# A change to a kernel

A Trainium2 kernel in raw Bass. Each change is traced through the code before it is run; then its result is given, and at the end why.

## The inputs

From the reference program:

~~~python
kernel_name = 'mk_macaron_d1_jaxref_r8_382a0a'
~~~

The reference program's inputs, by name, type and shape:

~~~text
L0_attn_x: float32 [1, 1024, 256]
L0_attn_Wq: float32 [256, 256]
L0_attn_Wk: float32 [256, 64]
L0_attn_Wv: float32 [256, 64]
L0_attn_Wo: float32 [256, 256]
L0_attn_bo: float32 [256]
L0_ffn_router_weight: float32 [8, 256]
L0_ffn_e_score_correction_bias: float32 [8]
L0_ffn_gate_w: float32 [8, 176, 256]
L0_ffn_up_w: float32 [8, 176, 256]
L0_ffn_down_w: float32 [8, 256, 176]
L0_ffn_shared_gate_w: float32 [352, 256]
L0_ffn_shared_up_w: float32 [352, 256]
L0_ffn_shared_down_w: float32 [256, 352]
~~~

## The kernel

This version passes the check below. Parts that the changes do not touch are left out, as marked.

~~~python
from contextlib import ExitStack
import concourse.bass as bass
from concourse import mybir
F32 = mybir.dt.float32
F32R = mybir.dt.float32r
BF16 = mybir.dt.bfloat16
I32 = mybir.dt.int32
ALU = mybir.AluOpType
ACT = mybir.ActivationFunctionType
AX_X = mybir.AxisListType.X
P = 128
T = 1024
TT = T // P
H = 256
HC = H // P
E = 8
NG = 4
I_MOE = 176
I_SHARED = 352
SH_BLOCKS = -(-I_SHARED // P)
RT_BLOCKS = E * I_MOE // P
BLOCKS = SH_BLOCKS + RT_BLOCKS
HALF = 512
STEPS = 2 * BLOCKS
LAST = BLOCKS - 2
GU = 4 * P
WB = GU + H
SCALE = 2.5
EPS = 1e-5
HEADS = 16
KV = 4
QG = HEADS // KV
D = 16
UNITS = TT * KV
QK_SCALE = 0.25
NEG = -1e30
GR = 2 * D
C_WQ = 0
C_WK = C_WQ + HC * QG * P
C_WV = C_WK + HC * P
C_WO = C_WV + HC * KV * D
C_RW = C_WO + QG * H
C_END = C_RW + HC * E
def macaron_kernel(nc, x_in, w_blocks, w_small, row_kind, router_bias, out_bias, out):
    with ExitStack() as ctx:
        def sb(name, shape, dt=F32, stack=ctx):
            return stack.enter_context(nc.sbuf_tensor(name, shape, dt))
        def sem(name):
            return ctx.enter_context(nc.semaphore(name))
        psum = ctx.enter_context(nc.psum_tensor("psum", [P, 8, 512], F32))
        bank = [psum[:, i, :] for i in range(8)]
        x = sb("x", [P, TT, H])
        xh = sb("xh", [P, HC, T], F32R)
# ... lines 54 to 61 left out
        zeros = sb("zeros", [P, 512], BF16)
# ... lines 63 to 66 left out
        kinds = sb("kinds", [P, 2])
        rbias = sb("rbias", [P, E])
        obias = sb("obias", [P, H])
        bst = sb("bst", [P, TT, 6])
        mv = sb("mv", [P, TT, 2])
        ve = sb("ve", [P, TT])
        lnv = sb("lnv", [P, TT])
        rs = sb("rs", [P, TT])
        nt = sb("nt", [P, 2, TT])
# ... lines 76 to 87 left out
            qs = sb("qs", [P, QG, T], F32R, attn_stack)
            qh = sb("qh", [P, 2, HALF], F32R, attn_stack)
            qb = sb("qb", [P, 2, HALF], F32, attn_stack)
# ... lines 91 to 95 left out
            vf = sb("vf", [P, TT + 1, KV, D], F32, attn_stack)
            vd = sb("vd", [P, TT, KV, D], F32, attn_stack)
            vc = sb("vc", [P, TT + 1, KV, GR], F32R, attn_stack)
            vdc = sb("vdc", [P, TT, KV, GR], F32R, attn_stack)
# ... lines 100 to 114 left out
        cw_dram = nc.dram_tensor("cw_dram", (TT * E, P), F32, kind="Internal").ap()
        s_x = [sem(f"s_x{k}") for k in range(2)]
        s_w = [sem(f"s_w{k}") for k in range(3)]
        s_small = sem("s_small")
        s_router = sem("s_router")
        s_rh = sem("s_rh")
        s_rl = sem("s_rl")
        s_const = sem("s_const")
        s_pool = sem("s_pool")
        s_ah = sem("s_ah")
        s_al = sem("s_al")
        s_dve = sem("s_dve")
        s_ve = sem("s_ve")
        s_ln = sem("s_ln")
        s_rs = sem("s_rs")
        s_xn = sem("s_xn")
        s_xt = sem("s_xt")
        s_xh = sem("s_xh")
        s_xl = sem("s_xl")
        s_lp = sem("s_lp")
# ... lines 135 to 153 left out
        s_down = sem("s_down")
        s_fin = sem("s_fin")
        s_xb = sem("s_xb")
        s_kp = sem("s_kp")
        s_kh = sem("s_kh")
        s_kl = sem("s_kl")
        s_vp = sem("s_vp")
        s_v = sem("s_v")
        s_qp = sem("s_qp")
        s_qh = sem("s_qh")
        s_qb = sem("s_qb")
        s_qs = sem("s_qs")
        s_pads = sem("s_pads")
        s_ring = [sem(f"s_ring{k}") for k in range(2)]
        s_qk = sem("s_qk")
        s_sel = sem("s_sel")
        s_nm = sem("s_nm")
        s_exp = sem("s_exp")
# ... lines 172 to 175 left out
        s_vz = sem("s_vz")
        s_vd = sem("s_vd")
        s_vch = sem("s_vch")
        s_vcl = sem("s_vcl")
        s_vr = [sem(f"s_vr{k}") for k in range(2)]
# ... lines 181 to 191 left out
        PAIRS = TT // 2
        block = ctx.enter_context(nc.Block())
        def small_part(k):
            return slice(k * C_RW // 3, (k + 1) * C_RW // 3)
# ... lines 196 to 199 left out
        def diagonal(v, k):
            return v[:, k, :].rearrange("p (g n) -> p g n", g=KV)[:, :, 0:GR]
# ... lines 202 to 209 left out
        def stage_of(b):
            return (b > 0) + (b > 4)
        N_CWB = [sum(len(expert_runs(b)) for b in range(RT_BLOCKS) if stage_of(b) == k) for k in range(3)]
        @block.sync
        def _(sp):
            x_tiles = x_in.rearrange("a (t p) h -> p (a t) h", p=P)
            sp.dma_start(x[:, 0:4, :], x_tiles[:, 0:4, :]).then_inc(s_x[0], 16)
            sp.dma_start(wraw[:, 0, :], w_blocks[:, 0, :]).then_inc(s_w[0], 16)
            sp.dma_start(x[:, 4:8, :], x_tiles[:, 4:8, :]).then_inc(s_x[1], 16)
            sp.dma_start(wraw[:, 1, :], w_blocks[:, 1, :]).then_inc(s_w[1], 16)
            sp.dma_start(wsm[:, C_RW:C_END], w_small[:, C_RW:C_END]).then_inc(s_router, 16)
            sp.dma_start(kinds[:], row_kind).then_inc(s_const, 16)
            sp.dma_start(rbias[:], router_bias.partition_broadcast(P)).then_inc(s_const, 16)
            sp.dma_start(obias[:], out_bias.partition_broadcast(P)).then_inc(s_const, 16)
            sp.dma_start(wsm[:, 0:C_RW], w_small[:, 0:C_RW]).then_inc(s_small, 16)
            for b in range(2, BLOCKS, 3):
                sp.dma_start(wraw[:, b:b + 3, :], w_blocks[:, b:b + 3, :]).then_inc(s_w[2], 16)
            def combine_weights(f):
                sp.wait_ge(s_cwc, f + 1)
                sp.dma_start(cw_dram, cwt[:]).then_inc(s_cwd, 16)
                sp.wait_ge(s_cwd, 16 * (f + 1))
                rows = cw_dram.rearrange("(e t) p -> e (t p)", e=E)
                for b in range(RT_BLOCKS):
                    if f == 0 and b == RT_BLOCKS - 3:
                        sp.wait_ge(s_al, 3)
                    for at, n, e in expert_runs(b):
                        sp.dma_start(cwb[at:at + n, b + 1, :], rows[e, :].partition_broadcast(n)).then_inc(s_cwb[stage_of(b)], 16)
            def to_places(i, k, first=False):
                if not first:
                    sp.wait_ge(s_qs, 2 * QG)
                    sp.wait_ge(s_kl, 2)
                    sp.wait_ge(s_qk, 4 * i - 4)
                alone = isinstance(i, int) and i == 0
                a = P if alone else 0
                w = slice(0, P) if alone else bass.ds(i * P - P, 2 * P)
                sp.dma_start(qring[:, k, :].rearrange("p (h q) -> p h q", h=QG).bitcast(F32), qs[:, :, bass.ds(i * P, P)].bitcast(F32)).then_inc(s_ring[k], 16)
                sp.dma_start(khring[:, k, a:2 * P].bitcast(F32), kh[:, w].bitcast(F32)).then_inc(s_ring[k], 16)
                sp.dma_start(klring[:, k, a:2 * P].bitcast(F32), kl[:, w].bitcast(F32)).then_inc(s_ring[k], 16)
                if not first:
                    sp.wait_ge(s_vcl, 4)
                    sp.wait_ge(s_av, 4 * i - 4)
                for dst, src in ((vprev, vc), (vdiff, vdc)):
                    v = src[:, bass.ds(i, 1), :, :].rearrange("p a g w -> p (a g) w")
                    sp.dma_start(diagonal(dst, k).bitcast(F32), v.bitcast(F32)).then_inc(s_vr[k], 16)
            combine_weights(0)
            sp.wait_ge(s_qs, QG)
            sp.wait_ge(s_kl, 1)
            sp.wait_ge(s_vcl, 2)
            to_places(0, 0, True)
            to_places(1, 1, True)
            with sp.Fori(1, TT // 2) as j:
                for k in range(2):
                    to_places(2 * j + k, k)
            combine_weights(1)
            out_tiles = out.rearrange("a (t p) h -> p (a t) h", p=P)
            for b in range(PAIRS):
                sp.wait_ge(s_fin, PAIRS + b + 1)
                sp.dma_start(out_tiles[:, 2 * b:2 * b + 2, :], x[:, 2 * b:2 * b + 2, :]).then_inc(s_out, 16)
            sp.wait_ge(s_out, 16 * PAIRS)
        @block.gpsimd
        def _(pool):
            pool.memset(ident[:], 0.0).then_inc(s_pool, 1)
            pool.memset(zeros[:], 0.0)
            pool.memset(negs[:, 0:P], 1.0 / 32)
            pool.memset(negs[:, P:2 * P], NEG)
            pool.memset(tie4[:], 1.0).then_inc(s_pool, 1)
            pool.memset(tie8[:], 1.0).then_inc(s_pool, 1)
            pool.wait_ge(s_pool, 3)
            pool.affine_select(out=ident[:], in_=ident[:], compare_op=ALU.not_equal, fill=1.0, base=0,
# ... lines 279 to 301 left out
            def low_parts(f):
                n = BLOCKS * f + 1
                low_gate_up(2, 0, n + 2)
                with pool.Fori(1, LAST // 2) as j:
                    for k in range(2):
                        low_gate_up(2 * j + k + 1, 1 - k, n + 2 * j + k + 1)
                        low_down(2 * j + k, k, n + 2 * j + k)
                low_gate_up(LAST + 1, 1, n + LAST + 1)
                low_down(LAST, 0, n + LAST)
                low_down(LAST + 1, 1, n + LAST + 1)
# ... lines 312 to 321 left out
            pool.memset(vf[:, 0, :, :], 0.0)
            pool.memset(vc[:, 0, :, :].bitcast(F32), 0.0).then_inc(s_vz, 1)
            pool.wait_ge(s_vz, 1)
            for h in range(2):
                a, z = h * TT // 2, (h + 1) * TT // 2
                pool.wait_ge(s_v, h + 1)
                pool.tensor_tensor(vd[:, a:z], vf[:, a + 1:z + 1, :, :], vf[:, a:z, :, :], ALU.subtract).then_inc(s_vd, 1)
                pool.wait_ge(s_vch, 2 * h + 1)
                pool.tensor_tensor(vc[:, a + 1:z + 1, :, D:GR], vf[:, a + 1:z + 1, :, :],
                                   vc[:, a + 1:z + 1, :, 0:D].bitcast(F32), ALU.subtract).then_inc(s_vcl, 1)
                pool.wait_ge(s_vch, 2 * h + 2)
                pool.tensor_tensor(vdc[:, a:z, :, D:GR], vd[:, a:z], vdc[:, a:z, :, 0:D].bitcast(F32),
                                   ALU.subtract).then_inc(s_vcl, 1)
# ... lines 335 to 346 left out
            def heads_low(i):
# ... lines 348 to 350 left out
                pool.tensor_tensor(ol[:], att[:], oh[:].bitcast(F32), ALU.subtract).then_inc(s_ol, 1)
                xs = x[:, i, :] if isinstance(i, int) else x[:, bass.ds(i, 1), :].rearrange("p a n -> p (a n)")
                pool.tensor_tensor(xs, xs, obias[:], ALU.add).then_inc(s_xb, 1)
            def unit_pair(j, first=False):
                for k in range(8):
# ... lines 356 to 359 left out
                    own_tile(j, k, first)
            unit_pair(0, True)
            with pool.Fori(1, TT // 2) as j:
                unit_pair(j)
            heads_low(TT - 1)
            low_parts(1)
        @block.scalar
        def _(act):
            def prep(p):
                if p:
                    act.preload_act_table_set("natural_log_exp_and_others")
                for h in range(2):
                    ts = slice(h * TT // 2, (h + 1) * TT // 2)
                    act.wait_ge(s_ve, 2 * p + h + 1)
                    act.activation(lnv[:, ts], ve[:, ts], ACT.Ln).then_inc(s_ln, 1)
                    act.wait_ge(s_ln, 4 * p + 2 * h + 1)
                    act.activation(rs[:, ts], lnv[:, ts], ACT.Exp, scale=-0.5).then_inc(s_ln, 1)
                    if p == 0 and h == 0:
                        first_blocks(0, 0)
                    for b in (2 * h, 2 * h + 1):
                        act.wait_ge(s_xt, PAIRS * p + b + 1)
                        act.activation(xh[:, :, 2 * P * b:2 * P * (b + 1)],
                                       bank[b].rearrange("p (c n) -> p c n", c=HC), ACT.Copy).then_inc(s_xh, 1)
            def high_gate_up(b, r, last):
                if last is not None:
                    act.wait_ge(s_u, last + 1)
                act.activation(wh[:, r, 0:GU], block_cols(b, 0, GU), ACT.Copy).then_inc(s_guh, 1)
            def high_down(b, r, last):
                if last is not None:
                    act.wait_ge(s_down, last + 1)
                act.activation(wh[:, r, GU:WB], block_cols(b, GU, WB), ACT.Copy).then_inc(s_dwh, 1)
            def half_step(f, j, k, first=False, last=False):
                s = STEPS * f + 4 * j + k
                act.wait_ge(s_g, s + 1)
                if not first:
                    act.wait_ge(s_hl, s - 3)
                act.activation(act_h[:, k, :], bank[4 + 2 * (k % 2)], ACT.Silu).then_inc(s_silu, 1)
                if first:
                    if k == 3:
                        high_gate_up(2, 0, s - 1)
                elif last:
                    if k == 0:
                        high_gate_up(LAST + 1, 1, s - 1)
                elif k % 2 == 0:
                    high_gate_up(2 * j + k // 2 + 1, (k // 2 + 1) % 2, s - 1)
                act.wait_ge(s_h, s + 1)
                if not first:
                    act.wait_ge(s_down, s - 3)
                act.activation(hh[:, k, :], act_h[:, k, :], ACT.Copy).then_inc(s_hh, 1)
                if last:
                    if k < 2:
                        high_down(LAST + k, k, s - 2)
                elif k % 2 == 0 and not first:
                    high_down(2 * j + k // 2, k // 2, s - 2)
            def first_blocks(f, b):
                if f == 0:
                    act.wait_ge(s_w[b], 16)
                high_gate_up(b, b, STEPS * f - 2 + b if f else None)
                high_down(b, b, STEPS * f - 2 + b if f else None)
            def ffn(f):
                def split_small(k):
                    if f == 0:
                        act.activation(ah[:, small_part(k)], wsm[:, small_part(k)], ACT.Copy).then_inc(s_ah, 1)
                half_step(f, 0, 0, first=True)
                if f == 0:
                    act.wait_ge(s_small, 16)
                split_small(0)
                half_step(f, 0, 1, first=True)
                split_small(1)
                act.wait_ge(s_logit, f + 1)
                act.activation(r8[:, 0, :], r8[:, 1, :], ACT.Exp, scale=-1.0).then_inc(s_er, 1)
                half_step(f, 0, 2, first=True)
                split_small(2)
                if f == 0:
                    act.wait_ge(s_w[2], 16 * 4)
                half_step(f, 0, 3, first=True)
                half_step(f, 1, 0)
                act.wait_ge(s_cwt, f + 1)
                act.activation(cwt[:], bank[7][0:TT * E, 0:P], ACT.Copy).then_inc(s_cwc, 1)
                for k in range(1, 4):
                    half_step(f, 1, k)
                with act.Fori(2, LAST // 2) as j:
                    for k in range(4):
                        half_step(f, j, k)
                for k in range(4):
                    half_step(f, LAST // 2, k, last=True)
            act.preload_act_table_set("natural_log_exp_and_others")
            prep(0)
            first_blocks(0, 1)
            act.wait_ge(s_router, 16)
            act.activation(rw[:, :, 0, :], wsm[:, C_RW:C_END].rearrange("p (c e) -> p c e", c=HC), ACT.Copy).then_inc(s_rh, 1)
            ffn(0)
            prep(1)
            for h in range(2):
                a, z = h * TT // 2, (h + 1) * TT // 2
                act.wait_ge(s_kp, h + 1)
                act.activation(kh[:, HALF * h:HALF * (h + 1)], bank[4], ACT.Copy).then_inc(s_kh, 1)
                act.wait_ge(s_v, h + 1)
                act.activation(vc[:, a + 1:z + 1, :, 0:D], vf[:, a + 1:z + 1, :, :], ACT.Copy).then_inc(s_vch, 1)
                act.wait_ge(s_vd, h + 1)
                act.activation(vdc[:, a:z, :, 0:D], vd[:, a:z], ACT.Copy).then_inc(s_vch, 1)
                for g in range(QG):
                    n = QG * h + g
                    act.wait_ge(s_qp, n + 1)
                    if n >= 2:
                        act.wait_ge(s_qs, n - 1)
                    b = bank[5 + g % 2]
                    act.activation(qh[:, n % 2, :], b, ACT.Copy, scale=QK_SCALE)
                    act.activation(qb[:, n % 2, :], b, ACT.Copy, scale=kinds[:, 0:1]).then_inc(s_qb, 1)
            for b in range(2):
                first_blocks(1, b)
            def unit(j, k, first=False):
                u = 8 * j + k
                s = k % 2
                if not (first and k == 0):
                    probs_high(u - 1, 1 - s, first and k < 3)
                if k in (1, 5) and not (first and k == 1):
                    inverse_sums(2 * j + (-1 if k == 1 else 0))
                act.wait_ge(s_nm, u + 1)
                if not (first and k < 2):
                    act.wait_ge(s_pt, u - 1)
                if k % 4 == 0 and not first:
                    act.wait_ge(s_rexp, 2 * j + k // 4 - 1)
                for h in range(QG):
                    lo = (h % 2) * 2 * P
                    i = act.activation(prob[:, s, h * P:(h + 1) * P], bank[2 * s + h // 2][:, lo:lo + P],
                                       ACT.Exp, bias=nmax[:, s, h:h + 1], accum_out=psums[:, k // 4, k % 4, h:h + 1])
                i.then_inc(s_exp, 1)
                if k in (2, 6) and not (first and k == 2):
                    heads_high(2 * j + (-1 if k == 2 else 0))
            def probs_high(u, s, first):
                act.wait_ge(s_pt, u + 1)
                if not first:
                    act.wait_ge(s_av, u - 1)
                act.activation(pall[:, s, 0, :], bank[4], ACT.Copy).then_inc(s_pah, 1)
            def inverse_sums(i):
                act.wait_ge(s_rt, i + 1)
                if not (isinstance(i, int) and i == 0):
                    act.wait_ge(s_att, i)
                act.activation(rden[:], bank[7], ACT.Copy).then_inc(s_rden, 1)
            def heads_high(i):
                act.wait_ge(s_att, i + 1)
                if not (isinstance(i, int) and i == 0):
                    act.wait_ge(s_wo, i)
                act.activation(oh[:], att[:], ACT.Copy).then_inc(s_oh, 1)
            for k in range(8):
                unit(0, k, True)
            with act.Fori(1, TT // 2) as j:
                for k in range(8):
                    unit(j, k)
            probs_high(UNITS - 1, 1, False)
            inverse_sums(TT - 1)
            heads_high(TT - 1)
            prep(2)
            ffn(1)
        @block.tensor
        def _(pe):
            def prep(p, h):
                if p == 0:
                    pe.wait_ge(s_pool, 6)
                for b in (2 * h, 2 * h + 1):
                    pe.wait_ge(s_xn, PAIRS * p + b + 1)
                    for c in range(HC):
                        for t in range(2):
                            at = (2 * c + t) * P
                            i = pe.transpose(bank[b][:, at:at + P], xn[:, 2 * b + t, c * P:(c + 1) * P], ident[:])
                    i.then_inc(s_xt, 1)
            def product(dst, left, right, n_left=None, first=True):
                pairs = [(0, 0), (0, 1), (1, 0)]
                chunks = len(left[0])
                for c in range(chunks):
                    for n, (a, b) in enumerate(pairs):
                        i = pe.matmul(dst, left[a][c], right[b][c], start=first and c == 0 and n == 0,
                                      stop=c == chunks - 1 and n == 2, skip_group_check=not first)
                return i
            def cols(w, at, n):
                return [w[:, at + c * n:at + (c + 1) * n] for c in range(HC)]
            def gate_up(f, j, k, t, r, first=False):
                s = STEPS * f + 4 * j + k
                if first:
                    pe.wait_ge(s_xl, PAIRS * 2 * f + 2 * t + 2)
                pe.wait_ge(s_gul, BLOCKS * f + 2 * j + r + 1)
                if not (first and k < 2):
# ... lines 543 to 547 left out
            def down(f, j, k, t, r):
                pe.wait_ge(s_dwl, BLOCKS * f + 2 * j + r + 1)
                pe.wait_ge(s_hl, STEPS * f + 4 * j + k + 1)
                for tt in range(4):
                    tile_ = 4 * t + tt
                    dst = bank[tile_ // 2][:, (tile_ % 2) * H:(tile_ % 2 + 1) * H]
                    left = [[v[:, k, tt * P:(tt + 1) * P]] for v in (hh, hl)]
                    right = [[w[:, r, GU:WB]] for w in (wh, wl)]
                    i = product(dst, left, right, first=False)
                i.then_inc(s_down, 1)
            def open_sums(banks):
                for b in banks:
                    pe.matmul(bank[b], zeros[:, 0:P], zeros[:], start=True, stop=False, skip_group_check=True)
# ... lines 561 to 567 left out
            def ffn(f):
                gate_up(f, 0, 0, 0, 0, True)
                prep(2 * f, 1)
                gate_up(f, 0, 1, 0, 1, True)
                if f == 0:
                    pe.wait_ge(s_rl, 1)
                pe.wait_ge(s_xl, PAIRS * (2 * f + 1))
                logits()
                open_sums((0, 1))
                down(f, 0, 0, 0, 0)
                gate_up(f, 0, 2, 1, 0, True)
                down(f, 0, 1, 0, 1)
                gate_up(f, 0, 3, 1, 1, True)
                pe.wait_ge(s_logit, f + 1)
                open_sums((2, 3))
                gate_up(f, 1, 0, 0, 0)
                down(f, 0, 2, 1, 0)
                pe.wait_ge(s_h, STEPS * f + 4)
                pe.wait_ge(s_cw, f + 1)
                pe.transpose(bank[7][0:TT * E, 0:P], r8[:, 6, :], ident[:]).then_inc(s_cwt, 1)
                pe.wait_ge(s_cwc, f + 1)
                gate_up(f, 1, 1, 1, 0)
                down(f, 0, 3, 1, 1)
                def rest_of_pair(j):
                    gate_up(f, j, 2, 0, 1)
                    down(f, j, 0, 0, 0)
                    gate_up(f, j, 3, 1, 1)
                    down(f, j, 1, 1, 0)
                with pe.Fori(1, LAST // 2 - 1) as j:
                    rest_of_pair(j)
                    gate_up(f, j + 1, 0, 0, 0)
                    down(f, j, 2, 0, 1)
                    gate_up(f, j + 1, 1, 1, 0)
                    down(f, j, 3, 1, 1)
                z = LAST // 2
                rest_of_pair(z - 1)
                gate_up(f, z, 0, 0, 0)
                down(f, z - 1, 2, 0, 1)
                gate_up(f, z, 1, 0, 1)
                down(f, z - 1, 3, 1, 1)
                gate_up(f, z, 2, 1, 0)
                down(f, z, 0, 0, 0)
                down(f, z, 1, 0, 1)
                gate_up(f, z, 3, 1, 1)
                down(f, z, 2, 1, 0)
                down(f, z, 3, 1, 1)
            parts = lambda at, n: [cols(w, at, n) for w in (ah, al)]
            xs = lambda a, z: [[v[:, c, a:z] for c in range(HC)] for v in (xh, xl)]
            prep(0, 0)
            ffn(0)
            prep(1, 0)
            prep(1, 1)
            for h in range(2):
                pe.wait_ge(s_xl, PAIRS + 2 * h + 2)
                if h:
                    pe.wait_ge(s_kl, h)
                product(bank[4], parts(C_WK, P), xs(HALF * h, HALF * (h + 1))).then_inc(s_kp, 1)
                if h:
                    pe.wait_ge(s_v, h)
                for t in range(TT // 2):
                    at = HALF * h + t * P
                    i = product(bank[7][:, t * KV * D:(t + 1) * KV * D], xs(at, at + P), parts(C_WV, KV * D))
                i.then_inc(s_vp, 1)
                for g in range(QG):
                    n = QG * h + g
                    if n >= 2:
                        pe.wait_ge(s_qb, n - 1)
                    left = [[w[:, C_WQ + (c * QG + g) * P:C_WQ + (c * QG + g + 1) * P] for c in range(HC)] for w in (ah, al)]
                    product(bank[5 + g % 2], left, xs(HALF * h, HALF * (h + 1))).then_inc(s_qp, 1)
            def scores(j, k, first):
                u, s, g, r = 8 * j + k, k % 2, k % 4, k // 4
                if g == 0:
                    pe.wait_ge(s_ring[r], 48 * (j + 1))
                if not (first and k < 2):
                    pe.wait_ge(s_exp, u - 1)
                rows = slice(32 * g, 32 * (g + 1))
                for h in range(QG):
                    q = qring[rows, r, h * P:(h + 1) * P]
                    lo = (h % 2) * 2 * P
                    b = bank[2 * s + h // 2]
                    if first and r == 0:
                        pe.matmul(b[:, lo:lo + P], negs[rows, 0:P], negs[rows, P:2 * P], start=True, stop=True)
                        a, z = P, 2 * P
                    else:
                        a, z = 0, 2 * P
                    pe.matmul(b[:, lo + a:lo + z], q, khring[rows, r, a:z], start=True, stop=False)
                    i = pe.matmul(b[:, lo + a:lo + z], q, klring[rows, r, a:z], start=False, stop=True)
                i.then_inc(s_qk, 1)
# ... lines 656 to 662 left out
            def values(j, g, s, r, first=False):
                i = 2 * j + r
                pe.wait_ge(s_pm, 4 * i + g + 1)
                if g == 0:
                    pe.wait_ge(s_vr[r], 32 * (j + 1))
                    if not first:
                        pe.wait_ge(s_att, i)
                cs = slice(g * P, (g + 1) * P)
                for w in range(2):
                    o = g == 0 and w == 0
                    pe.matmul(bank[6], vprev[:, r, cs], pall[:, s, w, :], start=o, stop=False, skip_group_check=True)
                for w in range(2):
                    m = pe.matmul(bank[6], vdiff[:, r, cs], pcur[:, s, w, :], start=False, stop=g == KV - 1 and w == 1, skip_group_check=True)
                m.then_inc(s_av, 1)
# ... lines 677 to 683 left out
            def project(i):
                pe.wait_ge(s_ol, i + 1)
                if not (isinstance(i, int) and i == 0):
                    pe.wait_ge(s_x2, i)
                left = [[v[:, h * P:(h + 1) * P] for h in range(QG)] for v in (oh, ol)]
                right = [[w[:, C_WO + h * H:C_WO + (h + 1) * H] for h in range(QG)] for w in (ah, al)]
                product(bank[5][:, 0:H], left, right).then_inc(s_wo, 1)
            def step(j, k, first=False):
                if k in (5, 1) and not (first and k == 1):
                    turn_sums(2 * j + (0 if k == 5 else -1))
                scores(j, k, first)
                if not (first and k == 0):
                    turn(8 * j + k - 1, (k + 1) % 2, first and k == 1)
                if not (first and k < 2):
                    values(j + (k - 2) // 8, (k - 2) % 4, k % 2, ((k - 2) // 4) % 2, first and k < 6)
                if k in (0, 4) and not (first):
                    project(2 * j + (-1 if k == 4 else -2))
            pe.wait_ge(s_qb, 2 * QG)
            for k in range(8):
                step(0, k, True)
            with pe.Fori(1, TT // 2) as j:
                for k in range(8):
                    step(j, k)
            turn(UNITS - 1, 1)
            values(TT // 2 - 1, 2, 0, 1)
            project(TT - 2)
            values(TT // 2 - 1, 3, 1, 1)
            turn_sums(TT - 1)
            project(TT - 1)
            prep(2, 0)
            ffn(1)
        @block.vector
        def _(dve):
            links = [0]
            def link(i):
                links[0] += 1
                i.then_inc(s_dve, 1)
                dve.wait_ge(s_dve, links[0])
            def stats(p, h):
                tiles = range(h * TT // 2, (h + 1) * TT // 2)
                ts = slice(tiles[0], tiles[-1] + 1)
                for t in tiles:
                    i = dve.bn_stats(bst[:, t, :], x[:, t, :])
                link(i)
                for t in tiles:
                    i = dve.bn_aggr(mv[:, t, :], bst[:, t, :])
                link(i)
                dve.tensor_scalar(ve[:, ts], mv[:, ts, 1], EPS, None, ALU.add).then_inc(s_ve, 1)
            def norm(p, h):
                tiles = range(h * TT // 2, (h + 1) * TT // 2)
                ts = slice(tiles[0], tiles[-1] + 1)
                dve.wait_ge(s_ln, 4 * p + 2 * h + 2)
                link(dve.tensor_tensor(nt[:, 0, ts], ve[:, ts], rs[:, ts], ALU.mult))
                link(dve.tensor_tensor(nt[:, 1, ts], nt[:, 0, ts], rs[:, ts], ALU.mult))
                link(dve.tensor_scalar(nt[:, 0, ts], nt[:, 1, ts], -0.5, 1.5, ALU.mult, ALU.add))
                link(dve.tensor_tensor(rs[:, ts], rs[:, ts], nt[:, 0, ts], ALU.mult))
                for b in (2 * h, 2 * h + 1):
                    for t in (2 * b, 2 * b + 1):
                        i = dve.tensor_scalar(xn[:, t, :], x[:, t, :], mv[:, t, 0:1], rs[:, t:t + 1],
                                              ALU.subtract, ALU.mult)
                    i.then_inc(s_xn, 1)
            def lows(p, h):
                for b in (2 * h, 2 * h + 1):
                    dve.wait_ge(s_xh, PAIRS * p + b + 1)
                    cs = slice(2 * P * b, 2 * P * (b + 1))
                    dve.tensor_tensor(xl[:, :, cs], bank[b].rearrange("p (c n) -> p c n", c=HC),
                                      xh[:, :, cs].bitcast(F32), ALU.subtract).then_inc(s_xl, 1)
            def route_scores(f):
                dve.wait_ge(s_lp, f + 1)
                lg = bank[3][:, 0:2 * TT * E].rearrange("p (t a e) -> p t a e", a=2, e=E)
                link(dve.tensor_copy(v3(r8[:, 0, :], E), lg[:, :, 0, :]))
                dve.tensor_tensor(v3(r8[:, 1, :], E), lg[:, :, 1, :], v3(r8[:, 0, :], E), ALU.add).then_inc(s_logit, 1)
            def rank(vals, n, tie, above, equal, dst):
                a = vals.unsqueeze(3).to_broadcast([P, TT, n, n])
# ... lines 758 to 767 left out
            def route_groups(f):
# ... lines 769 to 777 left out
                rank(v3(r4[:, 0, :], NG), NG, tie4, r16[:, 0, :], r16[:, 1, :], r4[:, 1, :])
                link(dve.tensor_scalar(r4[:, 2, :], r4[:, 1, :], 2.0, None, ALU.is_lt))
                gm = r4[:, 2, :].unsqueeze(2).to_broadcast([P, TT * NG, 2])
                link(dve.tensor_tensor(r8[:, 4, :].rearrange("p (g two) -> p g two", two=2), pairs, gm, ALU.mult))
            def route_experts(f):
                big = cwb[:, 3, :].rearrange("p (a n) -> p a n", a=2)
                rank(v3(r8[:, 4, :], E), E, tie8, big[:, 0, :], big[:, 1, :], r8[:, 5, :])
                link(dve.tensor_scalar(r8[:, 5, :], r8[:, 5, :], 2.0, None, ALU.is_lt))
                link(dve.tensor_tensor(r8[:, 5, :], r8[:, 5, :], r8[:, 2, :], ALU.mult))
                link(dve.tensor_reduce(r4[:, 3, 0:TT], v3(r8[:, 5, :], E), AX_X, ALU.add))
                link(dve.tensor_scalar(r4[:, 3, 0:TT], r4[:, 3, 0:TT], 1e-20, None, ALU.add))
                link(dve.reciprocal(r4[:, 3, TT:2 * TT], r4[:, 3, 0:TT]))
                link(dve.tensor_scalar(r4[:, 3, TT:2 * TT], r4[:, 3, TT:2 * TT], SCALE, None, ALU.mult))
                cw = r8[:, 6, :].rearrange("p (e t) -> p t e", e=E)
                dve.tensor_tensor(cw, v3(r8[:, 5, :], E), r4[:, 3, TT:2 * TT].unsqueeze(2).to_broadcast([P, TT, E]),
                                  ALU.mult).then_inc(s_cw, 1)
            def half_step(f, j, k, row=None):
                s = STEPS * f + 4 * j + k
                h = act_h[:, k, :]
                dve.wait_ge(s_silu, s + 1)
                if row is not None:
                    n = s + 1 - 4 * (f + 1)
                    dve.tensor_tensor(h, h, row, ALU.mult).then_inc(s_cwm, 1)
                    dve.wait_ge(s_cwm, n)
                dve.wait_ge(s_u, s + 1)
                dve.tensor_tensor(h, bank[5 + 2 * (k % 2)], h, ALU.mult).then_inc(s_h, 1)
                dve.wait_ge(s_hh, s + 1)
                dve.tensor_tensor(hl[:, k, :], h, hh[:, k, :].bitcast(F32), ALU.subtract).then_inc(s_hl, 1)
            def finish(f, h):
                dve.wait_ge(s_down, STEPS * (f + 1) - 2 + 2 * h)
                for b in (2 * h, 2 * h + 1):
                    xs = x[:, 2 * b:2 * b + 2, :].rearrange("p t h -> p (t h)")
                    i = dve.scalar_tensor_tensor(out=xs, in0=bank[b], scalar=0.5, in1=xs, op0=ALU.mult, op1=ALU.add)
                    i.then_inc(s_fin, 1)
            def ffn(f):
                def row_of(b, t):
                    if isinstance(b, int):
                        b = max(b - SH_BLOCKS + 1, 0)
                        return cwb[:, b, HALF * t:HALF * (t + 1)]
                    return cwb[:, bass.ds(b - SH_BLOCKS + 1, 1), HALF * t:HALF * (t + 1)].rearrange("p a n -> p (a n)")
                def pair(j):
                    for k in range(4):
                        half_step(f, j, k, row_of(2 * j + k // 2, k % 2))
                half_step(f, 0, 0)
                half_step(f, 0, 1)
                route_scores(f)
                route_groups(f)
                half_step(f, 0, 2)
                route_experts(f)
                half_step(f, 0, 3)
                dve.wait_ge(s_ones, f + 1)
                half_step(f, 1, 0, row_of(2, 0))
                half_step(f, 1, 1, row_of(2, 1))
                dve.wait_ge(s_cwb[0], 16 * N_CWB[0] * (f + 1))
                half_step(f, 1, 2, row_of(3, 0))
                half_step(f, 1, 3, row_of(3, 1))
                dve.wait_ge(s_cwb[1], 16 * N_CWB[1] * (f + 1))
                with dve.Fori(2, 4) as j:
                    pair(j)
                dve.wait_ge(s_cwb[2], 16 * N_CWB[2] * (f + 1))
                with dve.Fori(4, LAST // 2) as j:
                    pair(j)
                z = LAST // 2
                half_step(f, z, 0, row_of(LAST, 0))
                half_step(f, z, 1, row_of(LAST + 1, 0))
                half_step(f, z, 2, row_of(LAST, 1))
                finish(f, 0)
                half_step(f, z, 3, row_of(LAST + 1, 1))
                if f == 0:
                    dve.wait_ge(s_fin, PAIRS * f + 2)
                    stats(1, 0)
                    norm(1, 0)
                finish(f, 1)
                dve.wait_ge(s_fin, PAIRS * (f + 1))
            dve.wait_ge(s_x[0], 16)
            stats(0, 0)
            norm(0, 0)
            dve.wait_ge(s_x[1], 16)
            stats(0, 1)
            lows(0, 0)
            norm(0, 1)
            lows(0, 1)
            ffn(0)
            stats(1, 1)
            lows(1, 0)
            norm(1, 1)
            lows(1, 1)
            for h in range(2):
                cs = slice(HALF * h, HALF * (h + 1))
                dve.wait_ge(s_kh, h + 1)
                dve.tensor_tensor(kl[:, cs], bank[4], kh[:, cs].bitcast(F32), ALU.subtract).then_inc(s_kl, 1)
                dve.wait_ge(s_vp, h + 1)
                dve.tensor_copy(vf[:, 1 + h * TT // 2:1 + (h + 1) * TT // 2, :, :],
                                bank[7][:, 0:TT // 2 * KV * D].rearrange("p (t g d) -> p t g d", t=TT // 2, g=KV)).then_inc(s_v, 1)
                for n in range(QG * h, QG * (h + 1)):
                    dve.wait_ge(s_qb, n + 1)
                    dve.scalar_tensor_tensor(out=qs[:, n % QG, cs],
                                             in0=qh[:, n % 2, :].bitcast(F32), scalar=kinds[:, 1:2], in1=qb[:, n % 2, :],
                                             op0=ALU.mult, op1=ALU.add).then_inc(s_qs, 1)
            def pick_max(j, k):
                u, s = 8 * j + k, k % 2
                dve.wait_ge(s_qk, u + 1)
                dve.memset(idle[:], 0.0)
                v = psum[:, 2 * s:2 * s + 2, :].rearrange("p b (h w k) -> p (b h) w k", h=2, w=2)
                dve.copy_predicated(v[:, :, 0, :], sel_q[:].bitcast(I32), v[:, :, 1, :]).then_inc(s_sel, 1)
                dve.wait_ge(s_sel, u + 1)
                dve.tensor_reduce(nmax[:, s, :], v[:, :, 0, :], AX_X, ALU.max, negate=True).then_inc(s_nm, 1)
            def probs_low(u, s):
                dve.wait_ge(s_pah, u + 1)
# ... lines 887 to 895 left out
            def normalise(i):
# ... lines 897 to 899 left out
                dve.wait_ge(s_rden, i + 1)
                dve.tensor_tensor(att[:], bank[6], rden[:], ALU.mult).then_inc(s_att, 1)
            def add_heads(i):
                dve.wait_ge(s_wo, i + 1)
                dve.wait_ge(s_xb, i + 1)
                xs = x[:, i, :] if isinstance(i, int) else x[:, bass.ds(i, 1), :].rearrange("p a n -> p (a n)")
                dve.tensor_tensor(xs, bank[5][:, 0:H], xs, ALU.add).then_inc(s_x2, 1)
            def step(j, k, first=False):
                pick_max(j, k)
                if not (first and k == 0):
                    probs_low(8 * j + k - 1, (k + 1) % 2)
                if k == 4:
                    invert_sums(2 * j, 0)
                if k == 0 and not first:
                    invert_sums(2 * j - 1, 1)
                if k == 5:
                    normalise(2 * j)
                if k == 1 and not first:
                    normalise(2 * j - 1)
                if k in (0, 4) and not first:
                    add_heads(2 * j + (-1 if k == 4 else -2))
            dve.wait_ge(s_pads, 2)
            for k in range(8):
                step(0, k, True)
            with dve.Fori(1, TT // 2) as j:
                for k in range(8):
                    step(j, k)
            probs_low(UNITS - 1, 1)
            invert_sums(TT - 1, 1)
            add_heads(TT - 2)
            normalise(TT - 1)
            add_heads(TT - 1)
            dve.wait_ge(s_x2, TT)
            dve.memset(cwb[:, 0, :], 1.0).then_inc(s_ones, 1)
            stats(2, 0)
            norm(2, 0)
            stats(2, 1)
            lows(2, 0)
            norm(2, 1)
            lows(2, 1)
            ffn(1)
def _lay_out(np, a):
    def hidden_rows(shared, routed):
        pad = np.zeros((SH_BLOCKS * P - I_SHARED, H), np.float32)
        rows = np.concatenate([shared, pad, routed.reshape(E * I_MOE, H)])
        return rows.reshape(BLOCKS, P, H)
    gate = hidden_rows(a["L0_ffn_shared_gate_w"], a["L0_ffn_gate_w"]).reshape(BLOCKS, P, HC, P)
    up = hidden_rows(a["L0_ffn_shared_up_w"], a["L0_ffn_up_w"]).reshape(BLOCKS, P, HC, P)
    down = hidden_rows(a["L0_ffn_shared_down_w"].T, a["L0_ffn_down_w"].transpose(0, 2, 1))
    to_cols = lambda w: w.transpose(3, 0, 2, 1).reshape(P, BLOCKS, HC * P)
    blocks = np.concatenate([to_cols(gate), to_cols(up), down.transpose(1, 0, 2)], axis=2)
    wq = a["L0_attn_Wq"].reshape(HC, P, KV, QG, 1, D)
    wq = np.concatenate([wq, wq], axis=4).transpose(1, 0, 3, 2, 4, 5).reshape(P, HC * QG * P)
    wk = a["L0_attn_Wk"].reshape(HC, P, KV, 1, D)
# ... lines 954 to 959 left out
    kinds = np.zeros((P // (2 * D), 2, D, 2), np.float32)
# ... lines 961 to 967 left out
def kernel(**inputs):
# ... lines 969 to 974 left out
    args = [nc.dram_tensor(k, v.shape, _mybir.dt.from_np(v.dtype), kind="ExternalInput").ap() for k, v in arrays.items()]
    out = nc.dram_tensor("out_dram", (1, T, H), F32, kind="ExternalOutput").ap()
# ... lines 977 to 979 left out
~~~

## The check

Each version is built for the chip and then run in the instruction-level simulator with its race detector on. The run must end, and the outputs must be finite and agree with the reference within bounds. A version can fail by a data race, a semaphore race, a deadlock, NaN or inf, wrong values, a read of memory that it has not written, or a refusal by the build. The simulator fills memory that was never written with NaN and refuses most reads of bytes that still belong to an earlier tile.

## Change 1, to the kernel above

~~~diff
--- before.py
+++ after.py
@@ -22,6 +22,7 @@
 BLOCKS = SH_BLOCKS + RT_BLOCKS
 HALF = 512
 STEPS = 2 * BLOCKS
+WARM = 18
 LAST = BLOCKS - 2
 GU = 4 * P
 WB = GU + H
@@ -121,6 +122,7 @@
         s_rl = sem("s_rl")
         s_const = sem("s_const")
         s_pool = sem("s_pool")
+        s_zeros = sem("s_zeros")
         s_ah = sem("s_ah")
         s_al = sem("s_al")
         s_dve = sem("s_dve")
@@ -162,6 +164,7 @@
         s_qp = sem("s_qp")
         s_qh = sem("s_qh")
         s_qb = sem("s_qb")
+        s_qd = sem("s_qd")
         s_qs = sem("s_qs")
         s_pads = sem("s_pads")
         s_ring = [sem(f"s_ring{k}") for k in range(2)]
@@ -269,7 +272,7 @@
         @block.gpsimd
         def _(pool):
             pool.memset(ident[:], 0.0).then_inc(s_pool, 1)
-            pool.memset(zeros[:], 0.0)
+            pool.memset(zeros[:], 0.0).then_inc(s_zeros, 1)
             pool.memset(negs[:, 0:P], 1.0 / 32)
             pool.memset(negs[:, P:2 * P], NEG)
             pool.memset(tie4[:], 1.0).then_inc(s_pool, 1)
@@ -365,21 +368,17 @@
             low_parts(1)
         @block.scalar
         def _(act):
-            def prep(p):
-                if p:
-                    act.preload_act_table_set("natural_log_exp_and_others")
-                for h in range(2):
-                    ts = slice(h * TT // 2, (h + 1) * TT // 2)
-                    act.wait_ge(s_ve, 2 * p + h + 1)
-                    act.activation(lnv[:, ts], ve[:, ts], ACT.Ln).then_inc(s_ln, 1)
-                    act.wait_ge(s_ln, 4 * p + 2 * h + 1)
-                    act.activation(rs[:, ts], lnv[:, ts], ACT.Exp, scale=-0.5).then_inc(s_ln, 1)
-                    if p == 0 and h == 0:
-                        first_blocks(0, 0)
-                    for b in (2 * h, 2 * h + 1):
-                        act.wait_ge(s_xt, PAIRS * p + b + 1)
-                        act.activation(xh[:, :, 2 * P * b:2 * P * (b + 1)],
-                                       bank[b].rearrange("p (c n) -> p c n", c=HC), ACT.Copy).then_inc(s_xh, 1)
+            def inv_std(p, h):
+                ts = slice(h * TT // 2, (h + 1) * TT // 2)
+                act.wait_ge(s_ve, 2 * p + h + 1)
+                act.activation(lnv[:, ts], ve[:, ts], ACT.Ln).then_inc(s_ln, 1)
+                act.wait_ge(s_ln, 4 * p + 2 * h + 1)
+                act.activation(rs[:, ts], lnv[:, ts], ACT.Exp, scale=-0.5).then_inc(s_ln, 1)
+            def highs(p, h):
+                for b in (2 * h, 2 * h + 1):
+                    act.wait_ge(s_xt, PAIRS * p + b + 1)
+                    act.activation(xh[:, :, 2 * P * b:2 * P * (b + 1)],
+                                   bank[b].rearrange("p (c n) -> p c n", c=HC), ACT.Copy).then_inc(s_xh, 1)
             def high_gate_up(b, r, last):
                 if last is not None:
                     act.wait_ge(s_u, last + 1)
@@ -402,6 +401,8 @@
                         high_gate_up(LAST + 1, 1, s - 1)
                 elif k % 2 == 0:
                     high_gate_up(2 * j + k // 2 + 1, (k // 2 + 1) % 2, s - 1)
+                if last and k == 3 and f == 0:
+                    act.preload_act_table_set("natural_log_exp_and_others")
                 act.wait_ge(s_h, s + 1)
                 if not first:
                     act.wait_ge(s_down, s - 3)
@@ -444,28 +445,35 @@
                 for k in range(4):
                     half_step(f, LAST // 2, k, last=True)
             act.preload_act_table_set("natural_log_exp_and_others")
-            prep(0)
-            first_blocks(0, 1)
+            for h in range(2):
+                inv_std(0, h)
+                first_blocks(0, h)
+                highs(0, h)
             act.wait_ge(s_router, 16)
             act.activation(rw[:, :, 0, :], wsm[:, C_RW:C_END].rearrange("p (c e) -> p c e", c=HC), ACT.Copy).then_inc(s_rh, 1)
             ffn(0)
-            prep(1)
+            inv_std(1, 0)
             for h in range(2):
                 a, z = h * TT // 2, (h + 1) * TT // 2
+                highs(1, h)
+                if h == 0:
+                    inv_std(1, 1)
                 act.wait_ge(s_kp, h + 1)
                 act.activation(kh[:, HALF * h:HALF * (h + 1)], bank[4], ACT.Copy).then_inc(s_kh, 1)
-                act.wait_ge(s_v, h + 1)
-                act.activation(vc[:, a + 1:z + 1, :, 0:D], vf[:, a + 1:z + 1, :, :], ACT.Copy).then_inc(s_vch, 1)
-                act.wait_ge(s_vd, h + 1)
-                act.activation(vdc[:, a:z, :, 0:D], vd[:, a:z], ACT.Copy).then_inc(s_vch, 1)
                 for g in range(QG):
                     n = QG * h + g
                     act.wait_ge(s_qp, n + 1)
                     if n >= 2:
                         act.wait_ge(s_qs, n - 1)
-                    b = bank[5 + g % 2]
-                    act.activation(qh[:, n % 2, :], b, ACT.Copy, scale=QK_SCALE)
-                    act.activation(qb[:, n % 2, :], b, ACT.Copy, scale=kinds[:, 0:1]).then_inc(s_qb, 1)
+                    act.activation(qh[:, n % 2, :], bank[5 + g % 2], ACT.Copy, scale=QK_SCALE).then_inc(s_qh, 1)
+                    if g % 2 == 0:
+                        act.activation(qb[:, 0, :], bank[5], ACT.Copy, scale=kinds[:, 0:1]).then_inc(s_qb, 1)
+                    if g == 1:
+                        act.wait_ge(s_v, h + 1)
+                        act.activation(vc[:, a + 1:z + 1, :, 0:D], vf[:, a + 1:z + 1, :, :], ACT.Copy).then_inc(s_vch, 1)
+                    if g == 2:
+                        act.wait_ge(s_vd, h + 1)
+                        act.activation(vdc[:, a:z, :, 0:D], vd[:, a:z], ACT.Copy).then_inc(s_vch, 1)
             for b in range(2):
                 first_blocks(1, b)
             def unit(j, k, first=False):
@@ -510,7 +518,9 @@
             probs_high(UNITS - 1, 1, False)
             inverse_sums(TT - 1)
             heads_high(TT - 1)
-            prep(2)
+            for h in range(2):
+                inv_std(2, h)
+                highs(2, h)
             ffn(1)
         @block.tensor
         def _(pe):
@@ -613,11 +623,13 @@
                 down(f, z, 3, 1, 1)
             parts = lambda at, n: [cols(w, at, n) for w in (ah, al)]
             xs = lambda a, z: [[v[:, c, a:z] for c in range(HC)] for v in (xh, xl)]
+            pe.wait_ge(s_zeros, 1)
+            for n in range(WARM):
+                pe.matmul(bank[7], zeros[:, 0:P], zeros[:], start=True, stop=True)
             prep(0, 0)
             ffn(0)
-            prep(1, 0)
-            prep(1, 1)
             for h in range(2):
+                prep(1, h)
                 pe.wait_ge(s_xl, PAIRS + 2 * h + 2)
                 if h:
                     pe.wait_ge(s_kl, h)
@@ -631,7 +643,7 @@
                 for g in range(QG):
                     n = QG * h + g
                     if n >= 2:
-                        pe.wait_ge(s_qb, n - 1)
+                        pe.wait_ge(s_qs, n - 1)
                     left = [[w[:, C_WQ + (c * QG + g) * P:C_WQ + (c * QG + g + 1) * P] for c in range(HC)] for w in (ah, al)]
                     product(bank[5 + g % 2], left, xs(HALF * h, HALF * (h + 1))).then_inc(s_qp, 1)
             def scores(j, k, first):
@@ -719,12 +731,13 @@
                 links[0] += 1
                 i.then_inc(s_dve, 1)
                 dve.wait_ge(s_dve, links[0])
-            def stats(p, h):
+            def bn(h):
+                for t in range(h * TT // 2, (h + 1) * TT // 2):
+                    i = dve.bn_stats(bst[:, t, :], x[:, t, :])
+                link(i)
+            def variance(h):
                 tiles = range(h * TT // 2, (h + 1) * TT // 2)
                 ts = slice(tiles[0], tiles[-1] + 1)
-                for t in tiles:
-                    i = dve.bn_stats(bst[:, t, :], x[:, t, :])
-                link(i)
                 for t in tiles:
                     i = dve.bn_aggr(mv[:, t, :], bst[:, t, :])
                 link(i)
@@ -733,10 +746,11 @@
                 tiles = range(h * TT // 2, (h + 1) * TT // 2)
                 ts = slice(tiles[0], tiles[-1] + 1)
                 dve.wait_ge(s_ln, 4 * p + 2 * h + 2)
-                link(dve.tensor_tensor(nt[:, 0, ts], ve[:, ts], rs[:, ts], ALU.mult))
+                link(dve.scalar_tensor_tensor(out=nt[:, 0, ts], in0=ve[:, ts], scalar=-0.5, in1=rs[:, ts],
+                                              op0=ALU.mult, op1=ALU.mult))
                 link(dve.tensor_tensor(nt[:, 1, ts], nt[:, 0, ts], rs[:, ts], ALU.mult))
-                link(dve.tensor_scalar(nt[:, 0, ts], nt[:, 1, ts], -0.5, 1.5, ALU.mult, ALU.add))
-                link(dve.tensor_tensor(rs[:, ts], rs[:, ts], nt[:, 0, ts], ALU.mult))
+                link(dve.scalar_tensor_tensor(out=rs[:, ts], in0=nt[:, 1, ts], scalar=1.5, in1=rs[:, ts],
+                                              op0=ALU.add, op1=ALU.mult))
                 for b in (2 * h, 2 * h + 1):
                     for t in (2 * b, 2 * b + 1):
                         i = dve.tensor_scalar(xn[:, t, :], x[:, t, :], mv[:, t, 0:1], rs[:, t:t + 1],
@@ -791,7 +805,7 @@
                 cw = r8[:, 6, :].rearrange("p (e t) -> p t e", e=E)
                 dve.tensor_tensor(cw, v3(r8[:, 5, :], E), r4[:, 3, TT:2 * TT].unsqueeze(2).to_broadcast([P, TT, E]),
                                   ALU.mult).then_inc(s_cw, 1)
-            def half_step(f, j, k, row=None):
+            def half_step(f, j, k, row=None, meanwhile=None):
                 s = STEPS * f + 4 * j + k
                 h = act_h[:, k, :]
                 dve.wait_ge(s_silu, s + 1)
@@ -801,6 +815,8 @@
                     dve.wait_ge(s_cwm, n)
                 dve.wait_ge(s_u, s + 1)
                 dve.tensor_tensor(h, bank[5 + 2 * (k % 2)], h, ALU.mult).then_inc(s_h, 1)
+                if meanwhile:
+                    meanwhile()
                 dve.wait_ge(s_hh, s + 1)
                 dve.tensor_tensor(hl[:, k, :], h, hh[:, k, :].bitcast(F32), ALU.subtract).then_inc(s_hl, 1)
             def finish(f, h):
@@ -842,38 +858,57 @@
                 half_step(f, z, 1, row_of(LAST + 1, 0))
                 half_step(f, z, 2, row_of(LAST, 1))
                 finish(f, 0)
-                half_step(f, z, 3, row_of(LAST + 1, 1))
                 if f == 0:
-                    dve.wait_ge(s_fin, PAIRS * f + 2)
-                    stats(1, 0)
+                    dve.wait_ge(s_fin, 2)
+                    bn(0)
+                half_step(f, z, 3, row_of(LAST + 1, 1), (lambda: variance(0)) if f == 0 else None)
+                if f == 0:
                     norm(1, 0)
                 finish(f, 1)
-                dve.wait_ge(s_fin, PAIRS * (f + 1))
             dve.wait_ge(s_x[0], 16)
-            stats(0, 0)
+            bn(0)
+            variance(0)
             norm(0, 0)
             dve.wait_ge(s_x[1], 16)
-            stats(0, 1)
+            bn(1)
+            variance(1)
             lows(0, 0)
             norm(0, 1)
             lows(0, 1)
             ffn(0)
-            stats(1, 1)
-            lows(1, 0)
-            norm(1, 1)
-            lows(1, 1)
-            for h in range(2):
+            def keys_low(h):
                 cs = slice(HALF * h, HALF * (h + 1))
                 dve.wait_ge(s_kh, h + 1)
                 dve.tensor_tensor(kl[:, cs], bank[4], kh[:, cs].bitcast(F32), ALU.subtract).then_inc(s_kl, 1)
+            def take_values(h):
                 dve.wait_ge(s_vp, h + 1)
                 dve.tensor_copy(vf[:, 1 + h * TT // 2:1 + (h + 1) * TT // 2, :, :],
                                 bank[7][:, 0:TT // 2 * KV * D].rearrange("p (t g d) -> p t g d", t=TT // 2, g=KV)).then_inc(s_v, 1)
-                for n in range(QG * h, QG * (h + 1)):
-                    dve.wait_ge(s_qb, n + 1)
-                    dve.scalar_tensor_tensor(out=qs[:, n % QG, cs],
+            def both_parts(h):
+                for g in range(QG):
+                    n = QG * h + g
+                    if g % 2:
+                        dve.wait_ge(s_qp, n + 1)
+                        dve.tensor_scalar(qb[:, 1, :], bank[6], kinds[:, 0:1], None, ALU.mult).then_inc(s_qd, 1)
+                        dve.wait_ge(s_qd, n // 2 + 1)
+                    else:
+                        dve.wait_ge(s_qb, n // 2 + 1)
+                    dve.wait_ge(s_qh, n + 1)
+                    dve.scalar_tensor_tensor(out=qs[:, g, HALF * h:HALF * (h + 1)],
                                              in0=qh[:, n % 2, :].bitcast(F32), scalar=kinds[:, 1:2], in1=qb[:, n % 2, :],
                                              op0=ALU.mult, op1=ALU.add).then_inc(s_qs, 1)
+            lows(1, 0)
+            dve.wait_ge(s_fin, PAIRS)
+            bn(1)
+            variance(1)
+            keys_low(0)
+            norm(1, 1)
+            take_values(0)
+            both_parts(0)
+            lows(1, 1)
+            keys_low(1)
+            take_values(1)
+            both_parts(1)
             def pick_max(j, k):
                 u, s = 8 * j + k, k % 2
                 dve.wait_ge(s_qk, u + 1)
@@ -931,9 +966,11 @@
             add_heads(TT - 1)
             dve.wait_ge(s_x2, TT)
             dve.memset(cwb[:, 0, :], 1.0).then_inc(s_ones, 1)
-            stats(2, 0)
+            bn(0)
+            variance(0)
             norm(2, 0)
-            stats(2, 1)
+            bn(1)
+            variance(1)
             lows(2, 0)
             norm(2, 1)
             lows(2, 1)
~~~

### Trace

1. Hunks in order.
- `WARM = 18`; new semaphores `s_zeros`, `s_qd`.
- Pool: the memset of `zeros` now increments `s_zeros`.
- ACT: `prep` splits into `inv_std(p, h)` and `highs(p, h)`; the table preload moves to the last `half_step` of `ffn(0)`; `first_blocks(0, 1)` moves before `highs(0, 1)`.
- ACT middle phase: `qh` increments `s_qh`; `qb` is written by ACT for even g only (bank 5, `s_qb`); the `vc` and `vdc` copies move inside the g loop.
- PE: 18 matmuls into bank 7; `prep(1, h)` moves into the h loop; the wait for q banks changes from `s_qb` to `s_qs`.
- DVE: `stats` splits into `bn` and `variance`; `norm` is refactored; `half_step` gains `meanwhile`; the `s_fin` wait moves; the middle phase is reordered, with odd `qb` read from bank 6 under `s_qd`.

2. Warm matmuls. `pe.wait_ge(s_zeros, 1)` follows the only increment, on the memset of all 512 columns, so the operands are written. The output is 512 fp32, one bank. The Trainium skill says matmuls start and complete in program order, so the later `start=True` groups in bank 7 land after these. No engine reads bank 7 before a later PE signal. Closed.

3. Start-up order. ACT runs `inv_std(0,0)`, blocks 0, `highs(0,0)`, `inv_std(0,1)`, blocks 1, `highs(0,1)`. DVE issues `variance(1)` before `lows(0, 0)`, so `s_ve` reaches 2 without needing `highs`. PE reaches `prep(0,1)` after the first `gate_up`, which needs block 0 and `lows(0,0)`; both come earlier. `s_guh` and `s_dwh` still count block 0 then block 1. The order of waits in `first_low_parts` is left out. No cycle in the printed lines.

4. `norm` arithmetic. nt0 = -0.5·ve·rs, nt1 = nt0·rs, rs = (nt1 + 1.5)·rs. That equals the old rs·(1.5 - 0.5·ve·rs²). Each read-after-write among these three steps has a `link`, and `s_ln` at 4p+2h+2 covers the ACT write of `rs`. Values hold.

5. End of `ffn(0)`. `finish(0, 0)` brings `s_fin` to 2, then `dve.wait_ge(s_fin, 2)`, `bn(0)`, and `variance(0)` between `s_h` and the wait for `s_hh`. ACT produces `s_hh` without needing `s_ve` 3, so no cycle. `norm(1,0)` needs `s_ln` 6, from `inv_std(1,0)` after ACT leaves `ffn(0)`. `links` grows in program order outside the Fori loops. `bn(1)` has `dve.wait_ge(s_fin, PAIRS)` ahead of it, so the removed wait is replaced where x is read.

6. Does dropping the preload for p = 2 leave a wrong table? Between the preload in `ffn(0)` and `inv_std(2, 0)`, the printed ACT work is Ln, Exp and Copy. The Trainium skill lists exp and ln in that set, Copy in every set, and says the back end puts loads where needed. Closed.

7. Middle phase, h = 0. DVE: `lows(1,0)`, `bn(1)`, `variance(1)` (`s_ve` 4), `keys_low(0)`. ACT: `highs(1,0)`, `inv_std(1,1)` (`s_ln` 8), then `kh` after `s_kp` 1. PE: `prep(1,0)`, K into bank 4, V into bank 7, then q. `norm(1,1)` gets `s_ln` 8; `take_values(0)` gets `s_vp` 1. No cycle.

8. q loop by count. n = 0: ACT writes qh slot 0 (`s_qh` 1) and qb slot 0 (`s_qb` 1); DVE waits for both, `s_qs` 1. n = 1: ACT gives `s_qh` 2; DVE writes qb slot 1, `s_qd` 1, then `s_qs` 2. n = 2: PE and ACT wait for `s_qs` 1; `s_qb` becomes 2, which DVE awaits as n//2+1 = 2. n = 3: `s_qd` 2, `s_qs` 4. In h = 1, n = 4 and n = 6 take `s_qb` to 3 and 4; n = 5 and n = 7 take `s_qd` to 3 and 4. Final values: `s_qh` 8, `s_qs` 8, `s_qd` 4, `s_qb` 4. DVE's waits all match these, and slot reuse is covered by `s_qs`.

9. Can bank 6 be read by two engines at once? For odd g, ACT's `qh` copy and DVE's `tensor_scalar` both follow only `s_qp` n+1, with no order between them. The Trainium skill states that a ScalarE read with a VectorE read on one bank and quadrant raises a collision on silicon. The accesses are both reads, so no stored byte depends on the order. Whether the check's detector counts two reads is not settled here; it remains a possible fault that depends on timing.

10. Who else waits on `s_qb`, now that its total has halved? The PE hunk changes `pe.wait_ge(s_qb, n - 1)` to `s_qs`, but before attention PE still has `pe.wait_ge(s_qb, 2 * QG)`, in no hunk. 2·QG = 8. The only printed increment is under `if g % 2 == 0:`: g = 0 and 2, for h = 0 and 1, which is four. In the old code the eight `qb` activations supplied all eight, and DVE waited on them one at a time as n+1, so no separate unseen increment fits that count. The semaphore stops at 4.

11. Consequence. PE never runs `step(0, 0, True)`, so `s_qk` stays 0. DVE stops in `pick_max` at `dve.wait_ge(s_qk, u + 1)` with u = 0; ACT stops at `act.wait_ge(s_nm, 1)`; SP's later ring transfers wait on `s_qk`. Nothing left can increment `s_qb`. This holds on every schedule.

12. Weighing. The unmet wait `s_qb` ≥ 8 against a maximum of 4 is certain. The unordered bank 6 reads come earlier in time, but two reads are a doubtful finding for the check. The forecast is a hang, with PE stuck at the entrance to attention.

Verdict before the run: it deadlocks (chance of passing: 3 in 100).

### Result

The version failed with a data race.

~~~text
PsumBankConflict: PSUM bank conflict (core 0): DVE READ(psum) and the earlier Activation READ(psum) both use PSUM bank 6, partitions 0-31, and nothing orders them: the earlier instruction is Activation instruction #108 and engine DVE is only synchronized with Activation instructions through #107.
Prior Instruction I-727 : ACT Activation wait:S[s_qp]>=2 out=[dt.float32r@qh_set+512:[[1024, 128], [1, 512]]] in=[dt.float32@psum_set+3072:[[4096, 128], [1, 512]], 0, 0.25, 0] func=ActivationFunctionType.Copy  update:S[s_qh]++1
Current Instruction I-3316 : DVE TensorScalarPtr wait:S[s_qp]>=2 out=[dt.float32@qb_set+512:[[1024, 128], [1, 512]]] in=[dt.float32@psum_set+3072:[[4096, 128], [1, 512]], dt.float32@kinds_set:[[2, 128], [1, 1]]] op0=AluOpType.mult reverse0=False op1=AluOpType.bypass reverse1=False apply_transpose=False is_tensor_scalar_addr=False is_scalar_tensor_tensor=False is_tensor_tensor_scan=False negate_second_output=False  update:S[s_qd]++1
~~~

## Trying a fix

Step 9: Activation #108, I-727, copies bank 6 into qh while DVE I-3316 reads it; both wait only on s_qp at 2. DVE must wait on s_qh first. Step 10's stall stands behind it: PE's entrance wait needs s_qs, which reaches 2 * QG.

~~~diff
--- before.py
+++ after.py
@@ -711,5 +711,5 @@
                 if k in (0, 4) and not (first):
                     project(2 * j + (-1 if k == 4 else -2))
-            pe.wait_ge(s_qb, 2 * QG)
+            pe.wait_ge(s_qs, 2 * QG)
             for k in range(8):
                 step(0, k, True)
@@ -889,5 +889,5 @@
                     n = QG * h + g
                     if g % 2:
-                        dve.wait_ge(s_qp, n + 1)
+                        dve.wait_ge(s_qh, n + 1)
                         dve.tensor_scalar(qb[:, 1, :], bank[6], kinds[:, 0:1], None, ALU.mult).then_inc(s_qd, 1)
                         dve.wait_ge(s_qd, n // 2 + 1)
~~~

ACT reaches `s_qh` n + 1 without needing DVE's odd result, so bank 6 is read in turn and no cycle forms; the increment also implies the product, since ACT waited on `s_qp`. `s_qs` ends at 8, which opens attention after both engines' last reads of banks 5 and 6. The remaining risk is a left-out wait or shared storage upset by the reordered middle phase. Chance of passing: 82 in 100.

The patched version passed the check.

The pass confirms both hunks together, not on a chip; no run had the bank 6 hunk alone, so the stall at the entrance is shown by count only. The patch cures the fault. It gives up the overlap of the two bank 6 reads and leaves a second, redundant `s_qh` wait for odd g. ACT could instead wait for `s_qd` at n // 2 + 1 before its odd `qh` copy, though that form was not run.

## Why change 1 failed

The deciding rule is in the Trainium skill's PSUM page: two engines on one bank and quadrant collide, reads against reads included. A chip would be harmed where the reads overlap: error 1004, and mostly wrong data for the readers. Before the change both bank copies were on ACT, a strict FIFO queue by the same skill, and DVE read only `qh` and `qb`, after `s_qb`.

The trace in hindsight. Step 9 went wrong. It found the exact pair, then judged that "no stored byte depends on the order" and left open whether two reads count. The Trainium skill measures such a pair of reads as a collision in which readers mostly get wrong data, so what is stored in `qh` and `qb` can depend on it. That rule, together with the place of the `s_qh` wait after the `tensor_scalar`, showed the fault in the code before the run; that the check counts two reads is shown by its message.

Step 12 rightly placed these reads earlier in time, but ranked them below the hang.

Steps 10 and 11 hold by count. That hang was not run, because the race stopped the version first. The patched version does not have it: before the first `step(0, k, True)` PE waits for `s_qs` at 8, and DVE's eight `scalar_tensor_tensor` instructions bring it there.

To carry over. When a change leaves two engines using the same bank and quadrant of PSUM, check that a wait, direct or through other engines, puts the completion of one access before the start of the other, in either order. A shared wait on the producer does not order two readers, and reads against reads collide.
